# Packing the per-batch index and flag words side by side and loading them several at a time into the SP and Pool registers

A Trainium2 kernel in raw Bass, reviewed for correctness before it was run.

## The reference

~~~python
import numpy as np
import jax
import jax.numpy as jnp
def _softmax(x, axis=-1):
    return jax.nn.softmax(x, axis=axis)
def _gelu(x):
    return jax.nn.gelu(x, approximate=True)
def _silu(x):
    return jax.nn.silu(x)
def _sigmoid(x):
    return jax.nn.sigmoid(x)
def _layernorm(x, axis=-1, eps=1e-05):
    m = jnp.mean(x, axis=axis, keepdims=True)
    v = jnp.var(x, axis=axis, keepdims=True)
    return (x - m) / jnp.sqrt(v + eps)
def _scatter_add(tgt, idx, src, axis=0):
    return tgt.at[idx].add(src)
def _segment_sum(src, seg, n):
    return jax.ops.segment_sum(src, seg, n)
kernel_name = 'mk_cond_resid_d2_seqx_r2_c5e634'
def setup_inputs(seed: int=0):
    np.random.seed(seed)
    _w = jnp.asarray
    def _rec_inputs():
        import jax
        import jax.numpy as jnp
        _rk = jax.random.key(seed)
        x = -7.109e-05 + 0.9999 * jax.random.normal(jax.random.fold_in(_rk, 1), (128, 128, 1024), jnp.float32)
        _lenS = 128 - jax.random.randint(jax.random.fold_in(_rk, 7), (128,), 0, max(1, 128 // 4) + 1, jnp.int32)
        _lenS2 = 128 - jax.random.randint(jax.random.fold_in(_rk, 8), (128,), 0, max(1, 128 // 4) + 1, jnp.int32)
        itok_B_1_198 = jax.random.randint(jax.random.fold_in(_rk, 11), (128,), 1, 199, jnp.int32)
        itok_B_0_7 = jax.random.randint(jax.random.fold_in(_rk, 12), (128,), 0, 8, jnp.int32)
        fside_8xS_0 = -0.00162727 + 0.0609077 * jax.random.normal(jax.random.fold_in(_rk, 13), (8, 128), jnp.float32)
        return (x, itok_B_1_198, itok_B_0_7, fside_8xS_0)
    x, itok_B_1_198, itok_B_0_7, fside_8xS_0 = _rec_inputs()
    def _L0_cond_setup():
        import jax, jax.numpy as jnp
        import numpy as np
        B, C, T = (128, 128, 1024)
        S, D = (200, 128)
        key = jax.random.key(seed)
        k1, k2, k3 = jax.random.split(key, 3)
        x = jax.random.normal(k1, (B, C, T), dtype=jnp.float32)
        conditions = jax.random.randint(k2, (B,), 0, S, dtype=jnp.int64)
        weights = jax.random.normal(k3, (S, C, D), dtype=jnp.float32) / jnp.sqrt(jnp.float32(C))
        return {'x': x, 'conditions': conditions, 'weights': weights}
    _L0_cond_all = _L0_cond_setup()
    _L0_cond_in = {k: v for k, v in _L0_cond_all.items() if k in ('weights',)}
    del _L0_cond_all
    def _L1_cond_setup():
        import jax, jax.numpy as jnp
        import numpy as np
        B, C, T = (64, 128, 1024)
        D, N = (128, 8)
        key = jax.random.key(seed)
        k_x, k_s, k_w, k_b = jax.random.split(key, 4)
        scale = 1.0 / np.sqrt(C)
        x = jax.random.normal(k_x, (B, C, T), dtype=jnp.float32)
        subjects = jax.random.randint(k_s, (B,), 0, N, dtype=jnp.int64)
        weights = jax.random.normal(k_w, (N, C, D), dtype=jnp.float32) * scale
        bias = jax.random.normal(k_b, (N, D), dtype=jnp.float32) * scale
        return {'x': x, 'subjects': subjects, 'weights': weights, 'bias': bias}
    _L1_cond_all = _L1_cond_setup()
    _L1_cond_in = {k: v for k, v in _L1_cond_all.items() if k in ('weights',)}
    del _L1_cond_all
    return {'x': x, 'itok_B_1_198': itok_B_1_198, 'itok_B_0_7': itok_B_0_7, 'fside_8xS_0': fside_8xS_0, 'L0_cond_weights': _L0_cond_in['weights'], 'L1_cond_weights': _L1_cond_in['weights']}
def reference(x, itok_B_1_198, itok_B_0_7, fside_8xS_0, L0_cond_weights, L1_cond_weights):
    import jax
    import jax.numpy as jnp
    def _L0_cond_ref(x, conditions, weights):
        import jax, jax.numpy as jnp
        import numpy as np
        B, C, T = (128, 128, 1024)
        S, D = (200, 128)
        w = weights[conditions]
        return jnp.einsum('bct,bcd->bdt', x, w)
    def _L1_cond_ref(x, subjects, weights, bias):
        import jax, jax.numpy as jnp
        import numpy as np
        B, C, T = (64, 128, 1024)
        D, N = (128, 8)
        w = weights[subjects]
        b = bias[subjects]
        out = jnp.einsum('bct,bcd->bdt', x, w)
        out = out + b[:, :, None]
        return out
    x = x + _L0_cond_ref(x, itok_B_1_198, L0_cond_weights)
    x = x + _L1_cond_ref(x, itok_B_0_7, L1_cond_weights, fside_8xS_0)
    return x
_drawn_inputs = setup_inputs
def setup_inputs(seed=0):
    import zlib
    import numpy as np
    out = dict(_drawn_inputs(seed))
    spreads = {}
    factors = {}
    for name, (base, spread) in spreads.items():
        noise = np.random.default_rng([zlib.crc32(name.encode()), seed]).standard_normal(out[name].shape)
        drawn = base * np.exp(spread * noise) if base else spread * noise
        out[name] = jnp.asarray(drawn.astype(out[name].dtype))
    for name, factor in factors.items():
        out[name] = (out[name] * factor).astype(out[name].dtype)
    return out
~~~

## The kernel before

This version passed the check below.

~~~python
from contextlib import ExitStack
import concourse.bass as bass
from concourse import mybir
F32 = mybir.dt.float32
I32 = mybir.dt.int32
ALU = mybir.AluOpType
ACT = mybir.ActivationFunctionType
def conditioned_residual_kernel(nc, x, cond0, cond0_col, cond1, bias_t, w0_t, w1, out):
    B, C, T = x.shape
    N0, _, D = w0_t.shape
    N1 = w1.shape[0]
    assert C == D == 128
    PAIR = 2
    RING = 8
    PAIRS = B // PAIR
    ROUNDS = PAIRS // RING
    LAST = RING - 1
    LEAD = 2
    ROUND_B = RING * PAIR
    HALF = T // 2
    MB = 2
    YB = 2
    assert PAIRS % RING == 0 and HALF <= 512 and RING % MB == 0 and ROUND_B % YB == 0
    x_v = x.rearrange("(n k) c t -> n c k t", k=PAIR)
    out_v = out.rearrange("(n k) c t -> n c k t", k=PAIR)
    with ExitStack() as ctx:
        def sb(name, shape, dt=F32):
            return ctx.enter_context(nc.sbuf_tensor(name, shape, dt))
        def sem(name):
            return ctx.enter_context(nc.semaphore(name))
        xy = sb("xy", [C, RING, PAIR, T])
        w0_home = sb("w0_home", [C, B, D])
        w0_pick = sb("w0_pick", [C, RING, PAIR, D])
        j_all = sb("j_all", [C, N1, D + 1])
        j_pick = sb("j_pick", [C, RING, PAIR, D + 1])
        m_sb = sb("m_sb", [C, RING, PAIR, D])
        w1_sb = sb("w1_sb", [C, N1, D])
        bias_sb = sb("bias_sb", [D, N1])
        eye = sb("eye", [C, D])
        cond0_sb = sb("cond0_sb", [1, B], I32)
        cond1_sb = sb("cond1_sb", [1, B], I32)
        cond0_rows = sb("cond0_rows", [B, B], I32)
        cond0_col_sb = sb("cond0_col_sb", [B, 1], I32)
        cond0_f32 = sb("cond0_f32", [B, 1])
        batch_less_b = sb("batch_less_b", [B, B])
        same = sb("same", [B, B])
        same_batch = sb("same_batch", [B, B])
        home_less_b = sb("home_less_b", [B, 1])
        home_row = sb("home_row", [1, B], I32)
        at_home_row = sb("at_home_row", [1, B], I32)
        y_ps = ctx.enter_context(nc.psum_tensor("y_ps", [D, YB, 2, HALF], F32))
        m_ps = ctx.enter_context(nc.psum_tensor("m_ps", [C, MB, 512], F32))
        home_ps = ctx.enter_context(nc.psum_tensor("home_ps", [1, 512], F32))
        cond0_loaded = sem("cond0_loaded")
        cond1_loaded = sem("cond1_loaded")
        cond0_compared = sem("cond0_compared")
        batch_counted = sem("batch_counted")
        home_step = sem("home_step")
        home_turned = sem("home_turned")
        home_ready = sem("home_ready")
        w1_loaded = sem("w1_loaded")
        bias_loaded = sem("bias_loaded")
        x_loaded = [sem(f"x_loaded{s}") for s in range(RING)]
        w0_loaded = [sem(f"w0_loaded{s}") for s in range(RING)]
        stored = [sem(f"stored{s}") for s in range(RING)]
        last_x_loaded = [sem(f"last_x_loaded{n}") for n in range(2 * PAIR)]
        last_stored = sem("last_stored")
        eye_cleared = sem("eye_cleared")
        eye_ready = sem("eye_ready")
        bias_in_j = sem("bias_in_j")
        j_ready = sem("j_ready")
        picked = sem("picked")
        product_ready = sem("product_ready")
        m_ready = [sem(f"m_ready{s}") for s in range(MB)]
        y_ready = sem("y_ready")
        left_out = [sem(f"left_out{s}") for s in range(YB)]
        right_out = [sem(f"right_out{s}") for s in range(YB)]
        def half(h):
            return slice(h * HALF, (h + 1) * HALF)
        block = ctx.enter_context(nc.Block())
        @block.sync
        def _(sp):
            def load_w0(r, s, always=False):
                if not always:
                    sp.wait_ge(w0_loaded[s], r * (PAIR * 16))
                for k in range(PAIR):
                    b = r * ROUND_B + (s * PAIR + k)
                    i = sp.value_load(cond0_sb[0:1, bass.ds(b, 1)], min_val=0, max_val=N0 - 1)
                    needed = None if always else sp.value_load(at_home_row[0:1, bass.ds(b, 1)], min_val=0, max_val=1)
                    sp.dma_start(w0_home[:, bass.ds(b, 1), :].rearrange("k b c -> k (b c)"),
                                 w0_t[bass.ds(i, 1), :, :].rearrange("n k c -> (n k) c"), cond=needed)\
                      .then_inc(w0_loaded[s], 16)
            def load_x(r, s):
                sp.dma_start(xy[:, s, :, :],
                             x_v[bass.ds(r * RING + s, 1), :, :, :].rearrange("n c k t -> (n c) k t"))\
                  .then_inc(x_loaded[s], 16)
            sp.dma_start(cond0_sb[:], cond0).then_inc(cond0_loaded, 16)
            for s in range(LEAD):
                load_x(0, s)
            sp.wait_ge(cond0_loaded, 16)
            for s in range(LEAD):
                load_w0(0, s, always=True)
            for s in range(LEAD, RING):
                load_w0(0, s, always=True)
                load_x(0, s)
            sp.wait_ge(home_ready, 2)
            for s in range(LEAD):
                load_w0(1, s)
            with sp.Fori(1, ROUNDS - 1) as r:
                for s in range(RING):
                    load_w0(*((r, s + LEAD) if s + LEAD < RING else (r + 1, s + LEAD - RING)))
                    sp.wait_ge(stored[s], r * 16)
                    load_x(r, s)
            for s in range(RING - 1):
                if s + LEAD < RING:
                    load_w0(ROUNDS - 1, s + LEAD)
                sp.wait_ge(stored[s], (ROUNDS - 1) * 16)
                load_x(ROUNDS - 1, s)
            sp.wait_ge(stored[LAST], (ROUNDS - 1) * 16)
            for k in range(PAIR):
                for h in range(2):
                    sp.dma_start(xy[:, LAST, k, half(h)], x[B - PAIR + k, :, half(h)])\
                      .then_inc(last_x_loaded[2 * k + h], 16)
            for k in range(PAIR):
                b = LAST * PAIR + k
                sp.wait_ge(left_out[b % YB], (ROUNDS - 1) * (ROUND_B // YB) + b // YB + 1)
                sp.dma_start(out[B - PAIR + k, :, half(0)], xy[:, LAST, k, half(0)]).then_inc(last_stored, 16)
            sp.wait_ge(last_stored, 2 * PAIR * 16)
        @block.gpsimd
        def _(pool):
            def pick(r, s):
                pool.wait_ge(w0_loaded[s], r * (PAIR * 16) + PAIR * 16)
                for k in range(PAIR):
                    b = r * ROUND_B + (s * PAIR + k)
                    home = pool.value_load(home_row[0:1, bass.ds(b, 1)], min_val=0, max_val=B - 1)
                    nc.gpsimd.tensor_copy(w0_pick[:, s, k, :],
                                          w0_home[:, bass.ds(home, 1), :].rearrange("k b c -> k (b c)"))
                    i = pool.value_load(cond1_sb[0:1, bass.ds(b, 1)], min_val=0, max_val=N1 - 1)
                    last = nc.gpsimd.tensor_copy(
                        j_pick[:, s, k, :], j_all[:, bass.ds(i, 1), :].rearrange("c n d -> c (n d)"))
                last.then_inc(picked, 1)
            nc.gpsimd.memset(eye[:], 0.0).then_inc(eye_cleared, 1)
            pool.wait_ge(eye_cleared, 1)
            nc.gpsimd.affine_select(out=eye[:], in_=eye[:], compare_op=ALU.not_equal, fill=1.0, base=0,
                                    pattern=[[-1, D]], channel_multiplier=1).then_inc(eye_ready, 1)
            nc.gpsimd.iota(batch_less_b[:], pattern=[[1, B]], base=-B, channel_multiplier=0,
                           allow_small_or_imprecise_dtypes=True).then_inc(batch_counted, 1)
            pool.wait_ge(cond1_loaded, 16)
            pool.wait_ge(home_ready, 2)
            pool.wait_ge(bias_in_j, 1)
            pool.wait_ge(j_ready, 1)
            for s in range(RING):
                pick(0, s)
            with pool.Fori(1, ROUNDS) as r:
                for s in range(RING):
                    pool.wait_ge(stored[s], r * 16)
                    pick(r, s)
        @block.tensor
        def _(pe):
            def product(r, s, first=False):
                pe.wait_ge(picked, r * RING + (s + 1))
                if not first or s >= MB:
                    pe.wait_ge(m_ready[s % MB], r * (RING // MB) + s // MB)
                for k in range(PAIR):
                    last = nc.tensor.matmul(m_ps[:, s % MB, k * D:(k + 1) * D], w0_pick[:, s, k, :],
                                            j_pick[:, s, k, 0:D], start=True, stop=True)
                last.then_inc(product_ready, 1)
            def results(r, s, k, first=False, last=False):
                b = s * PAIR + k
                if k == 0:
                    if not last:
                        pe.wait_ge(x_loaded[s], r * 16 + 16)
                    pe.wait_ge(m_ready[s % MB], r * (RING // MB) + (s // MB + 1))
                for h in range(2):
                    if last:
                        pe.wait_ge(last_x_loaded[2 * k + h], 16)
                    if not first or b >= YB:
                        pe.wait_ge((left_out, right_out)[h][b % YB], r * (ROUND_B // YB) + b // YB)
                    nc.tensor.matmul(y_ps[:, b % YB, h, :], m_sb[:, s, k, :], xy[:, s, k, half(h)],
                                     start=True, stop=True).then_inc(y_ready, 1)
            pe.wait_ge(eye_ready, 1)
            pe.wait_ge(home_step, 4)
            nc.tensor.matmul(home_ps[0:1, 0:B], home_less_b[:], eye[:], start=True, stop=True)\
              .then_inc(home_turned, 1)
            product(0, 0, first=True)
            for s in range(1, RING):
                results(0, s - 1, 0, first=True)
                product(0, s, first=True)
                results(0, s - 1, 1, first=True)
            with pe.Fori(1, ROUNDS) as r:
                results(r - 1, LAST, 0)
                product(r, 0)
                results(r - 1, LAST, 1)
                for s in range(1, RING):
                    results(r, s - 1, 0)
                    product(r, s)
                    results(r, s - 1, 1)
            for k in range(PAIR):
                results(ROUNDS - 1, LAST, k, last=True)
        @block.vector
        def _(dve):
            dve.wait_ge(cond0_compared, 32)
            nc.vector.tensor_copy(cond0_f32[:], cond0_col_sb[:]).then_inc(home_step, 1)
            dve.wait_ge(home_step, 1)
            nc.vector.tensor_scalar(same[:], cond0_rows[:], cond0_f32[:], None, ALU.is_equal).then_inc(home_step, 1)
            dve.wait_ge(home_step, 2)
            dve.wait_ge(batch_counted, 1)
            nc.vector.tensor_tensor(same_batch[:], same[:], batch_less_b[:], ALU.mult).then_inc(home_step, 1)
            dve.wait_ge(home_step, 3)
            nc.vector.tensor_reduce(home_less_b[:], same_batch[:], mybir.AxisListType.X, ALU.min)\
              .then_inc(home_step, 1)
            dve.wait_ge(home_turned, 1)
            nc.vector.tensor_scalar(home_row[:], home_ps[0:1, 0:B], float(B), None, ALU.add).then_inc(home_ready, 1)
            nc.vector.tensor_tensor(at_home_row[:], home_ps[0:1, 0:B], batch_less_b[0:1, :], ALU.is_equal)\
              .then_inc(home_ready, 1)
            dve.wait_ge(bias_loaded, 16)
            nc.vector.tensor_copy(j_all[:, :, D:D + 1], bias_sb[:].rearrange("d (n o) -> d n o", o=1))\
              .then_inc(bias_in_j, 1)
            dve.wait_ge(w1_loaded, 16)
            dve.wait_ge(eye_ready, 1)
            for n in range(N1):
                last = nc.vector.tensor_tensor(j_all[:, n, 0:D], w1_sb[:, n, :], eye[:], ALU.add)
            last.then_inc(j_ready, 1)
            def sum_m(r, s):
                dve.wait_ge(picked, r * RING + (s + 1))
                dve.wait_ge(product_ready, r * RING + (s + 1))
                nc.vector.tensor_tensor(m_sb[:, s, :, :],
                                        m_ps[:, s % MB, 0:PAIR * D].rearrange("c (k d) -> c k d", k=PAIR),
                                        j_pick[:, s, :, 0:D], ALU.add).then_inc(m_ready[s % MB], 1)
            def left(r, s, k):
                b = s * PAIR + k
                dve.wait_ge(y_ready, r * (2 * ROUND_B) + (2 * b + 1))
                nc.vector.tensor_scalar(xy[:, s, k, half(0)], y_ps[:, b % YB, 0, :], j_pick[:, s, k, D:D + 1], None,
                                        ALU.add).then_inc(left_out[b % YB], 1)
            sum_m(0, 0)
            with dve.Fori(0, ROUNDS - 1) as r:
                for s in range(RING):
                    left(r, s, 0)
                    sum_m(*((r, s + 1) if s < LAST else (r + 1, 0)))
                    left(r, s, 1)
            for s in range(RING):
                left(ROUNDS - 1, s, 0)
                if s < LAST:
                    sum_m(ROUNDS - 1, s + 1)
                left(ROUNDS - 1, s, 1)
        @block.scalar
        def _(act):
            def right(r, s, k):
                b = s * PAIR + k
                if k == 0:
                    act.wait_ge(picked, r * RING + (s + 1))
                act.wait_ge(y_ready, r * (2 * ROUND_B) + (2 * b + 2))
                nc.scalar.activation(xy[:, s, k, half(1)], y_ps[:, b % YB, 1, :], ACT.Identity,
                                     bias=j_pick[:, s, k, D:D + 1]).then_inc(right_out[b % YB], 1)
            def store(r, s):
                for k in range(PAIR):
                    b = s * PAIR + k
                    act.wait_ge(left_out[b % YB], r * (ROUND_B // YB) + (b // YB + 1))
                    act.wait_ge(right_out[b % YB], r * (ROUND_B // YB) + (b // YB + 1))
                act.dma_start(out_v[bass.ds(r * RING + s, 1), :, :, :].rearrange("n c k t -> (n c) k t"),
                              xy[:, s, :, :]).then_inc(stored[s], 16)
            act.dma_start(cond0_rows[:], cond0.to_broadcast([B, B])).then_inc(cond0_compared, 16)
            act.dma_start(cond0_col_sb[:], cond0_col).then_inc(cond0_compared, 16)
            act.dma_start(cond1_sb[:], cond1).then_inc(cond1_loaded, 16)
            act.dma_start(bias_sb[:], bias_t).then_inc(bias_loaded, 16)
            act.dma_start(w1_sb[:], w1.rearrange("n c d -> c n d")).then_inc(w1_loaded, 16)
            with act.Fori(0, ROUNDS - 1) as r:
                for s in range(RING):
                    for k in range(PAIR):
                        right(r, s, k)
                    store(r, s)
            for s in range(RING - 1):
                for k in range(PAIR):
                    right(ROUNDS - 1, s, k)
                store(ROUNDS - 1, s)
            for k in range(PAIR):
                b = LAST * PAIR + k
                right(ROUNDS - 1, LAST, k)
                act.wait_ge(right_out[b % YB], (ROUNDS - 1) * (ROUND_B // YB) + b // YB + 1)
                act.dma_start(out[B - PAIR + k, :, half(1)], xy[:, LAST, k, half(1)]).then_inc(last_stored, 16)
            for s in range(RING):
                act.wait_ge(stored[s], (ROUNDS if s < LAST else ROUNDS - 1) * 16)
def kernel(x, itok_B_1_198, itok_B_0_7, fside_8xS_0, L0_cond_weights, L1_cond_weights):
    import numpy as np
    import concourse.bacc as bacc
    from concourse.bass_utils import run_bass_kernel_spmd
    nc = bacc.Bacc("TRN2", target_bir_lowering=False, num_devices=1)
    x = np.ascontiguousarray(x)
    arrays = {
        "x": x,
        "cond0": np.ascontiguousarray(itok_B_1_198).reshape(1, -1),
        "cond0_col": np.ascontiguousarray(itok_B_1_198).reshape(-1, 1),
        "cond1": np.ascontiguousarray(itok_B_0_7).reshape(1, -1),
        "bias_t": np.ascontiguousarray(np.asarray(fside_8xS_0).T),
        "w0_t": np.ascontiguousarray(np.asarray(L0_cond_weights).transpose(0, 2, 1)),
        "w1": np.ascontiguousarray(L1_cond_weights),
    }
    aps = [nc.dram_tensor(name, a.shape, mybir.dt.from_np(a.dtype), kind="ExternalInput").ap()
           for name, a in arrays.items()]
    out = nc.dram_tensor("out", x.shape, mybir.dt.from_np(x.dtype), kind="ExternalOutput").ap()
    conditioned_residual_kernel(nc, *aps, out)
    result = run_bass_kernel_spmd(nc, [arrays], core_ids=[0])
    return result.results[0]["out"]
~~~

## The change

The change reduces the number of register loads that SP and Pool perform for each pair of batches. The words an engine needs for one batch now sit next to each other: `load_words` holds the weight index and the at-home flag, and `pick_words` holds the home slot and the subject index. One multi-word load per pair replaces the separate `value_load` calls. Each array is first filled by a DMA of the index repeated twice, so every word is defined, and VectorE then overwrites the one column that it computes.

~~~diff
--- before.py
+++ after.py
@@ -4,9 +4,9 @@
 F32 = mybir.dt.float32
 I32 = mybir.dt.int32
 ALU = mybir.AluOpType
 ACT = mybir.ActivationFunctionType
-def conditioned_residual_kernel(nc, x, cond0, cond0_col, cond1, bias_t, w0_t, w1, out):
+def conditioned_residual_kernel(nc, x, cond0, cond0_col, cond0_twice, cond1_twice, bias_t, w0_t, w1, out):
     B, C, T = x.shape
     N0, _, D = w0_t.shape
     N1 = w1.shape[0]
     assert C == D == 128
@@ -36,19 +36,17 @@
         m_sb = sb("m_sb", [C, RING, PAIR, D])
         w1_sb = sb("w1_sb", [C, N1, D])
         bias_sb = sb("bias_sb", [D, N1])
         eye = sb("eye", [C, D])
-        cond0_sb = sb("cond0_sb", [1, B], I32)
-        cond1_sb = sb("cond1_sb", [1, B], I32)
+        load_words = sb("load_words", [1, B, 2], I32)
+        pick_words = sb("pick_words", [1, B, 2], I32)
         cond0_rows = sb("cond0_rows", [B, B], I32)
         cond0_col_sb = sb("cond0_col_sb", [B, 1], I32)
         cond0_f32 = sb("cond0_f32", [B, 1])
         batch_less_b = sb("batch_less_b", [B, B])
         same = sb("same", [B, B])
         same_batch = sb("same_batch", [B, B])
         home_less_b = sb("home_less_b", [B, 1])
-        home_row = sb("home_row", [1, B], I32)
-        at_home_row = sb("at_home_row", [1, B], I32)
         y_ps = ctx.enter_context(nc.psum_tensor("y_ps", [D, YB, 2, HALF], F32))
         m_ps = ctx.enter_context(nc.psum_tensor("m_ps", [C, MB, 512], F32))
         home_ps = ctx.enter_context(nc.psum_tensor("home_ps", [1, 512], F32))
         cond0_loaded = sem("cond0_loaded")
@@ -82,20 +80,25 @@
         def _(sp):
             def load_w0(r, s, always=False):
                 if not always:
                     sp.wait_ge(w0_loaded[s], r * (PAIR * 16))
-                for k in range(PAIR):
-                    b = r * ROUND_B + (s * PAIR + k)
-                    i = sp.value_load(cond0_sb[0:1, bass.ds(b, 1)], min_val=0, max_val=N0 - 1)
-                    needed = None if always else sp.value_load(at_home_row[0:1, bass.ds(b, 1)], min_val=0, max_val=1)
-                    sp.dma_start(w0_home[:, bass.ds(b, 1), :].rearrange("k b c -> k (b c)"),
-                                 w0_t[bass.ds(i, 1), :, :].rearrange("n k c -> (n k) c"), cond=needed)\
+                first = r * ROUND_B + s * PAIR
+                _, words = nc.values_load_multi_w_load_instructions(
+                    load_words[0:1, bass.ds(first, PAIR), :].rearrange("o b f -> o (b f)"),
+                    engines=(mybir.EngineType.SP,),
+                    skip_runtime_bounds_check_because="each word is checked against its own range below")
+                for k in range(PAIR):
+                    i = nc.s_assert_within(words[2 * k], 0, N0 - 1)
+                    needed = None if always else nc.s_assert_within(words[2 * k + 1], 0, 1)
+                    sp.dma_start(w0_home[:, bass.ds(first + k, 1), :].rearrange("k b c -> k (b c)"),
+                                 w0_t[bass.ds(i, 1), :, :].rearrange("n k c -> (n k) c"),
+                                 cond=needed)\
                       .then_inc(w0_loaded[s], 16)
             def load_x(r, s):
                 sp.dma_start(xy[:, s, :, :],
                              x_v[bass.ds(r * RING + s, 1), :, :, :].rearrange("n c k t -> (n c) k t"))\
                   .then_inc(x_loaded[s], 16)
-            sp.dma_start(cond0_sb[:], cond0).then_inc(cond0_loaded, 16)
+            sp.dma_start(load_words[:].rearrange("o b f -> o (b f)"), cond0_twice).then_inc(cond0_loaded, 16)
             for s in range(LEAD):
                 load_x(0, s)
             sp.wait_ge(cond0_loaded, 16)
             for s in range(LEAD):
@@ -129,14 +132,17 @@
         @block.gpsimd
         def _(pool):
             def pick(r, s):
                 pool.wait_ge(w0_loaded[s], r * (PAIR * 16) + PAIR * 16)
-                for k in range(PAIR):
-                    b = r * ROUND_B + (s * PAIR + k)
-                    home = pool.value_load(home_row[0:1, bass.ds(b, 1)], min_val=0, max_val=B - 1)
+                _, words = nc.values_load_multi_w_load_instructions(
+                    pick_words[0:1, bass.ds(r * ROUND_B + s * PAIR, PAIR), :].rearrange("o b f -> o (b f)"),
+                    engines=(mybir.EngineType.Pool,),
+                    skip_runtime_bounds_check_because="each word is checked against its own range below")
+                for k in range(PAIR):
+                    home = nc.s_assert_within(words[2 * k], 0, B - 1)
+                    i = nc.s_assert_within(words[2 * k + 1], 0, N1 - 1)
                     nc.gpsimd.tensor_copy(w0_pick[:, s, k, :],
                                           w0_home[:, bass.ds(home, 1), :].rearrange("k b c -> k (b c)"))
-                    i = pool.value_load(cond1_sb[0:1, bass.ds(b, 1)], min_val=0, max_val=N1 - 1)
                     last = nc.gpsimd.tensor_copy(
                         j_pick[:, s, k, :], j_all[:, bass.ds(i, 1), :].rearrange("c n d -> c (n d)"))
                 last.then_inc(picked, 1)
             nc.gpsimd.memset(eye[:], 0.0).then_inc(eye_cleared, 1)
@@ -209,10 +215,13 @@
             dve.wait_ge(home_step, 3)
             nc.vector.tensor_reduce(home_less_b[:], same_batch[:], mybir.AxisListType.X, ALU.min)\
               .then_inc(home_step, 1)
             dve.wait_ge(home_turned, 1)
-            nc.vector.tensor_scalar(home_row[:], home_ps[0:1, 0:B], float(B), None, ALU.add).then_inc(home_ready, 1)
-            nc.vector.tensor_tensor(at_home_row[:], home_ps[0:1, 0:B], batch_less_b[0:1, :], ALU.is_equal)\
+            dve.wait_ge(cond1_loaded, 16)
+            nc.vector.tensor_scalar(pick_words[:, :, 0], home_ps[0:1, 0:B], float(B), None, ALU.add)\
+              .then_inc(home_ready, 1)
+            dve.wait_ge(cond0_loaded, 16)
+            nc.vector.tensor_tensor(load_words[:, :, 1], home_ps[0:1, 0:B], batch_less_b[0:1, :], ALU.is_equal)\
               .then_inc(home_ready, 1)
             dve.wait_ge(bias_loaded, 16)
             nc.vector.tensor_copy(j_all[:, :, D:D + 1], bias_sb[:].rearrange("d (n o) -> d n o", o=1))\
               .then_inc(bias_in_j, 1)
@@ -260,9 +269,9 @@
                 act.dma_start(out_v[bass.ds(r * RING + s, 1), :, :, :].rearrange("n c k t -> (n c) k t"),
                               xy[:, s, :, :]).then_inc(stored[s], 16)
             act.dma_start(cond0_rows[:], cond0.to_broadcast([B, B])).then_inc(cond0_compared, 16)
             act.dma_start(cond0_col_sb[:], cond0_col).then_inc(cond0_compared, 16)
-            act.dma_start(cond1_sb[:], cond1).then_inc(cond1_loaded, 16)
+            act.dma_start(pick_words[:].rearrange("o b f -> o (b f)"), cond1_twice).then_inc(cond1_loaded, 16)
             act.dma_start(bias_sb[:], bias_t).then_inc(bias_loaded, 16)
             act.dma_start(w1_sb[:], w1.rearrange("n c d -> c n d")).then_inc(w1_loaded, 16)
             with act.Fori(0, ROUNDS - 1) as r:
                 for s in range(RING):
@@ -289,9 +298,10 @@
     arrays = {
         "x": x,
         "cond0": np.ascontiguousarray(itok_B_1_198).reshape(1, -1),
         "cond0_col": np.ascontiguousarray(itok_B_1_198).reshape(-1, 1),
-        "cond1": np.ascontiguousarray(itok_B_0_7).reshape(1, -1),
+        "cond0_twice": np.repeat(np.asarray(itok_B_1_198), 2).reshape(1, -1),
+        "cond1_twice": np.repeat(np.asarray(itok_B_0_7), 2).reshape(1, -1),
         "bias_t": np.ascontiguousarray(np.asarray(fside_8xS_0).T),
         "w0_t": np.ascontiguousarray(np.asarray(L0_cond_weights).transpose(0, 2, 1)),
         "w1": np.ascontiguousarray(L1_cond_weights),
     }
~~~

## The check

The check is the build for the chip, then a run in the instruction-level simulator with its race detector on. The run must end, and the outputs must be finite and agree with the reference within bounds. The ways it can end:

A. it passes
B. a data race: two accesses to the same memory (SBUF, PSUM or DRAM) that nothing orders, a PSUM bank conflict among them
C. a semaphore race: a wait that different increments can meet, or an increment or clear that is not ordered with a wait and can change what the wait sees
D. deadlock or hang: instructions wait on each other for ever, whether the build finds the cycle, the simulator stops, or the run times out
E. NaN or inf turns up in an output or on the way
F. wrong values: finite, but they differ from the reference by more than the check allows
G. a read of memory that was never written or still holds another tile's data, or an access out of bounds
H. the build refuses the kernel: no space, an operand or instruction that the hardware rules do not allow, or a check of the builder such as low-precision accumulation
I. the chip stops the program with an error

## The review, before the run

**`load_words`, least trust.** There are two writers. The SP DMA of `cond0_twice` fills all 256 words. VectorE later overwrites column 1 for all 128 batches with `nc.vector.tensor_tensor(load_words[:, :, 1], ..., ALU.is_equal)`. VectorE does `dve.wait_ge(cond0_loaded, 16)` first, so DMA against VectorE is ordered.

The reader is SP, through `load_words[0:1, bass.ds(first, PAIR), :]`. That is four words per pair: columns 0 and 1 of two batches.

For rounds 1 to 7 SP has passed `sp.wait_ge(home_ready, 2)`, so those reads follow the VectorE write.

Round 0 is different. `load_w0(0, s, always=True)` runs for s = 0..7 before that wait, gated only by `cond0_loaded`. The load is unconditional, so it also reads words 1 and 3 of each group, which are column 1 of batches 0..15. `always` only suppresses the use: `needed = None if always else ...`.

VectorE's write waits on `home_turned`, `cond1_loaded` and `cond0_loaded`. None of these comes from SP's register loads. The path to `home_turned` runs through `cond0_compared`, `batch_counted`, `eye_ready` and `home_step`, all fed by ACT DMAs, Pool, VectorE and PE. Nothing orders the 16 reads of column 1 against the write, in either direction.

The timing gives no accidental order either. SP works through eight slots of register loads and DMA starts while the short VectorE and PE chain finishes.

The old code kept the flag in `at_home_row`, read only when `always` was false and so only after `home_ready`. The packing removed that separation. The values remain harmless, because round 0 discards the flag words and column 0 never changes. A race detector judges accesses, not use. The conflict would escape only if the builder split the load per word and dropped the unused ones, or if register loads were not tracked.

**`pick_words`.** The ACT DMA fills it, and VectorE writes column 0 after the added `dve.wait_ge(cond1_loaded, 16)`. Pool reads only after `cond1_loaded`, `home_ready` 2, `bias_in_j` and `j_ready`. This is ordered on every trip. Pool has no early round, so SP's problem does not repeat here.

**Semaphores.** `cond0_loaded` and `cond1_loaded` each get one increment of 16 and are waited on at 16 by two engines, with no clear. `home_ready` still gets two increments from VectorE, and both waiters ask for 2. The `w0_loaded`, `stored`, `picked`, `m_ready` and `left_out` counts are untouched. The conditional DMA's `.then_inc` is as in the passing version.

**Deadlock.** VectorE's new waits are on DMAs that SP and ACT issue early, without needing VectorE. No cycle.

**Layout.** `np.repeat(..., 2)` gives c0,c0,c1,c1, which matches `[1, B, 2]` flattened as `(b f)`. `words[2k]` is column 0 and `words[2k+1]` is column 1. For SP these are weight index and flag; for Pool, home and subject. The order of `arrays` matches the new signature.

**Initialised memory.** Both columns are DMA-filled before any read, so no unwritten word is loaded.

**Operands.** The `[:, :, 0]` and `[:, :, 1]` outputs are [1, 128] with a step of two int32 words in SBUF, and they match their inputs in shape. Each VectorE instruction has one PSUM tensor input. Dtypes are as before.

**Bounds.** Each used word is narrowed by `nc.s_assert_within` to the same range as before. Unused round-0 words are not asserted, so a weight index in the flag column trips nothing. Four registers live per pair is a small increase.

**Numerics and PSUM.** The matmuls, bank use and output math are unchanged. Home numbers up to 128 are exact in fp32.

Chances: A 0.13, B 0.76, C 0.02, D 0.01, E 0.005, F 0.015, G 0.01, H 0.045, I 0.005.

Forecast: B

## The result

The version failed with a data race.

~~~text
RaceCondition: Single-core race (core 0)
WRITE(load_words) without proper synchronization with prior op READ(load_words) which is SP_sequencer instruction #10, but this WRITE is only synchronized with SP_sequencer instructions through #7.
Prior Instruction I-60 :  SP TensorLoad wait:S[cond0_loaded]>=16 out=[R[SP_tmp_load_load_words_56], R[SP_tmp_load_load_words_57], R[SP_tmp_load_load_words_58], R[SP_tmp_load_load_words_59]] in=[dt.int32@load_words_set:[[256, 1], [1, 4]]] 
Current Instruction I-3011 : DVE TensorTensor wait:S[cond0_loaded]>=16 out=[dt.int32@load_words_set+1:[[256, 1], [2, 128]]] in=[dt.float32@home_ps_set:[[512, 1], [1, 128]], dt.float32@batch_less_b_set:[[128, 1], [1, 128]]] op=AluOpType.is_equal  update:S[home_ready]++1
~~~

## The repair

A later version passed the same check. Against the failing version:

~~~diff
--- before.py
+++ after.py
@@ -38,6 +38,7 @@
         bias_sb = sb("bias_sb", [D, N1])
         eye = sb("eye", [C, D])
         load_words = sb("load_words", [1, B, 2], I32)
+        first_words = sb("first_words", [1, ROUND_B], I32)
         pick_words = sb("pick_words", [1, B, 2], I32)
         cond0_rows = sb("cond0_rows", [B, B], I32)
         cond0_col_sb = sb("cond0_col_sb", [B, 1], I32)
@@ -49,6 +50,7 @@
         y_ps = ctx.enter_context(nc.psum_tensor("y_ps", [D, YB, 2, HALF], F32))
         m_ps = ctx.enter_context(nc.psum_tensor("m_ps", [C, MB, 512], F32))
         home_ps = ctx.enter_context(nc.psum_tensor("home_ps", [1, 512], F32))
+        first_loaded = sem("first_loaded")
         cond0_loaded = sem("cond0_loaded")
         cond1_loaded = sem("cond1_loaded")
         cond0_compared = sem("cond0_compared")
@@ -78,33 +80,37 @@
         block = ctx.enter_context(nc.Block())
         @block.sync
         def _(sp):
-            def load_w0(r, s, always=False):
-                if not always:
-                    sp.wait_ge(w0_loaded[s], r * (PAIR * 16))
-                first = r * ROUND_B + s * PAIR
-                _, words = nc.values_load_multi_w_load_instructions(
-                    load_words[0:1, bass.ds(first, PAIR), :].rearrange("o b f -> o (b f)"),
-                    engines=(mybir.EngineType.SP,),
-                    skip_runtime_bounds_check_because="each word is checked against its own range below")
-                for k in range(PAIR):
-                    i = nc.s_assert_within(words[2 * k], 0, N0 - 1)
-                    needed = None if always else nc.s_assert_within(words[2 * k + 1], 0, 1)
-                    sp.dma_start(w0_home[:, bass.ds(first + k, 1), :].rearrange("k b c -> k (b c)"),
-                                 w0_t[bass.ds(i, 1), :, :].rearrange("n k c -> (n k) c"),
-                                 cond=needed)\
-                      .then_inc(w0_loaded[s], 16)
+            def words_of(words):
+                return nc.values_load_multi_w_load_instructions(
+                    words, engines=(mybir.EngineType.SP,),
+                    skip_runtime_bounds_check_because="each word is checked against its own range below")[1]
+            def load_one(b, s, i, needed):
+                sp.dma_start(w0_home[:, bass.ds(b, 1), :].rearrange("k b c -> k (b c)"),
+                             w0_t[bass.ds(nc.s_assert_within(i, 0, N0 - 1), 1), :, :].rearrange("n k c -> (n k) c"),
+                             cond=needed).then_inc(w0_loaded[s], 16)
+            def load_w0_first(s):
+                words = words_of(first_words[0:1, s * PAIR:(s + 1) * PAIR])
+                for k in range(PAIR):
+                    load_one(s * PAIR + k, s, words[k], None)
+            def load_w0(r, s):
+                sp.wait_ge(w0_loaded[s], r * (PAIR * 16))
+                b = r * ROUND_B + s * PAIR
+                words = words_of(load_words[0:1, bass.ds(b, PAIR), :].rearrange("o b f -> o (b f)"))
+                for k in range(PAIR):
+                    load_one(b + k, s, words[2 * k], nc.s_assert_within(words[2 * k + 1], 0, 1))
             def load_x(r, s):
                 sp.dma_start(xy[:, s, :, :],
                              x_v[bass.ds(r * RING + s, 1), :, :, :].rearrange("n c k t -> (n c) k t"))\
                   .then_inc(x_loaded[s], 16)
+            sp.dma_start(first_words[:], cond0[:, 0:ROUND_B]).then_inc(first_loaded, 16)
             sp.dma_start(load_words[:].rearrange("o b f -> o (b f)"), cond0_twice).then_inc(cond0_loaded, 16)
             for s in range(LEAD):
                 load_x(0, s)
-            sp.wait_ge(cond0_loaded, 16)
+            sp.wait_ge(first_loaded, 16)
             for s in range(LEAD):
-                load_w0(0, s, always=True)
+                load_w0_first(s)
             for s in range(LEAD, RING):
-                load_w0(0, s, always=True)
+                load_w0_first(s)
                 load_x(0, s)
             sp.wait_ge(home_ready, 2)
             for s in range(LEAD):
~~~

## Which parts matter

Each of these was run through the same check:

- only the part of the repair at lines 41 to 41 (from `pick_words = sb("pick_words", [1, B, 2], I32)`) of the failing version: failed with a data race, as before
- only the part of the repair at lines 52 to 52 (from `cond0_loaded = sem("cond0_loaded")`) of the failing version: failed with a data race, as before
- the repair without its part at lines 100 to 100 (from `sp.dma_start(load_words[:].rearrange("o b f -> o (b f)"), cond0_twice)`) of the failing version: deadlocked ("DeadlockException: Deadlock detected! / simulate(): machine quiescent with 13 timeline(s) still parked — deadlock: /   core 0 I-1551: parked on SemWait { wait: SyncWait { sync_type: semaphore, id: 118, ant_name: Some("w0_loaded0"), wait_mode: sem_ge_imm, wait_value: Some(32), wait_reg: None }, receive_overhead_ns: 8 }")

## Why

The fault is in round 0 of the weight loads. `load_w0(0, s, always=True)` builds its register load from `load_words[0:1, bass.ds(first, PAIR), :]`, whatever `always` is. That load takes four words: the weight index and the flag of two batches. `always` only decides whether a flag is used: `needed = None if always else ...`. So round 0 reads the flag column without needing it.

The flag column has a second writer, `nc.vector.tensor_tensor(load_words[:, :, 1], ..., ALU.is_equal)`. In code order SP issues the `cond0_twice` DMA, issues two x loads, passes `sp.wait_ge(cond0_loaded, 16)` and performs the round-0 loads. Only after all eight slots does it reach `sp.wait_ge(home_ready, 2)`.

VectorE waits for `home_turned`, `cond1_loaded` and `cond0_loaded` before its write. The first goes back to PE, VectorE, Pool and ACT DMAs, and the second is an ACT DMA. Only `cond0_loaded` comes from SP, by a DMA issued before the register loads. Its completion says nothing about later reads by SP. This fits "only synchronized with SP_sequencer instructions through #7" while the read is #10, though the numbering itself is not printed.

The tool's operands show the overlap. I-60 reads `load_words_set:[[256, 1], [1, 4]]`, words 0 to 3. With `first` = 0 this is round 0, slot 0. I-3011 writes from `load_words_set+1` with step 2, 128 times: words 1, 3, 5 and so on. They share words 1 and 3. Both carry `wait:S[cond0_loaded]>=16`, which is the completion of one DMA, and the write does not wait for the read. The other seven round-0 loads overlap the write in the same way; the message names only the first.

The kernel before held the flag in `at_home_row`, which SP read only when `always` was false, after `home_ready`. Putting flag and index in one buffer and reading them by one load removed that separation.

The repair gives round 0 its own buffer. `load_w0_first` reads `first_words[0:1, s * PAIR:(s + 1) * PAIR]`, which holds only indices and which VectorE never writes. `load_w0` loses `always` and touches `load_words` only after `home_ready` 2. The second `home_ready` increment sits on the VectorE write, which itself waited for `cond0_loaded`. SP may therefore drop its own wait on `cond0_loaded`. This is a cure: the unordered access no longer exists.

The declarations of `first_words` and `first_loaded` are needed for that, but each alone still failed with a data race. The new DMA, `sp.dma_start(first_words[:], cond0[:, 0:ROUND_B]).then_inc(first_loaded, 16)`, is also necessary. Without it the run deadlocked. On SP, `sp.wait_ge(first_loaded, 16)` stands before every `load_w0_first`, and nothing else increments `first_loaded`. SP stays there, so `w0_loaded[0]` never rises. The printed waiter wants `w0_loaded0` at 32. SP's own wait for 32, in `load_w0(1, 0)`, lies past the place where it is stopped, so the printed waiter is Pool's `pick(0, 0)`.

Splitting out the helpers `words_of` and `load_one` is only arrangement. The rewritten load functions and the changed wait were not run apart from the rest.

## On a chip

By the code, the values would probably come out right on a chip: round 0 discards the flag words it reads, and VectorE never writes the index words. This rests on the code alone. No chip run is shown, and the Trainium skill's overview, "Trainium Architecture — The Big Picture", still calls unsynchronised access to the same memory a real hazard.

## The review in hindsight

The review was right in letter and in cause. The deciding step was "`always` only suppresses the use", followed by tracing each of VectorE's waits to its source and finding none that comes from SP's register loads. Comparing with `at_home_row` showed why the earlier version was free of the fault.

The review left open whether the builder would split the load per word. I-60 closes that: it is a single `TensorLoad` with four output registers and a `[1, 4]` input.

One sentence is weak. "The timing gives no accidental order either" rests on no counted times. It was also not needed, since the tool complained although the read was the prior operation in its run.

## What to carry to other kernels

When separate small buffers are packed into one so that a single wide load can fetch several fields, the load takes on the ordering needs of every field, including those it discards. For each trip, and above all for a first round that skips a field, check that every writer of any word in its range is ordered with the load: for a writer on another engine, as here, either a wait before the load covers that write or that writer waits for the load. Another engine's wait on a DMA's completion does not by itself order that engine against what the issuing engine does after it started that DMA.
